# A change to a kernel

A Trainium2 kernel in raw Bass for eight cores. Each change is traced through the code before it is run; then its result is given, and at the end why.

## The inputs

From the reference program:

~~~python
kernel_name = 'mk_seq_postln_d1_jaxref_1024_b865d0'
~~~

The reference program's inputs, by name, type and shape, before any split over the cores:

~~~text
L0_attn_hidden_states: float32 [8, 4096, 1024]
L0_attn_W_qkv: float32 [2048, 1024]
L0_attn_conv_w: float32 [2048, 1, 4]
L0_attn_W_z: float32 [1024, 1024]
L0_attn_W_b: float32 [16, 1024]
L0_attn_W_a: float32 [16, 1024]
L0_attn_dt_bias: float32 [16]
L0_attn_A_log: float32 [16]
L0_attn_norm_weight: float32 [64]
L0_attn_W_out: float32 [1024, 1024]
L0_ffn_w_gate: float32 [4096, 1024]
L0_ffn_w_up: float32 [4096, 1024]
L0_ffn_w_down: float32 [1024, 4096]
~~~

## The kernel

This version passes the check below. Parts that the changes do not touch are left out, as marked.

~~~python
import numpy as np
from contextlib import ExitStack
import concourse.bass as bass
import concourse.mybir as mybir
# ... lines 5 to 11 stand in the diff
D = 1024
NH = 16
NJ = 8
DK = 64
DV = 64
CONV = 2048
INNER = 4096
C = 128
# ... lines 20 to 25 stand in the diff
    NCH = NGR * CPG
    NTT = seq_len // 128
    nc = bass.Bass("TRN2", target_bir_lowering=False)
    x_d = nc.dram_tensor("x", [seq_len, D], F32, kind="ExternalInput").ap()
    wqkv_d = nc.dram_tensor("wqkv", [CONV, D], F32, kind="ExternalInput").ap()
    convw_d = nc.dram_tensor("convw", [CONV, 4], F32, kind="ExternalInput").ap()
    wz_d = nc.dram_tensor("wz", [D, D], F32, kind="ExternalInput").ap()
    wba_d = nc.dram_tensor("wba", [32, D], F32, kind="ExternalInput").ap()
# ... lines 34 to 36 left out
    wout_d = nc.dram_tensor("wout", [D, D], F32, kind="ExternalInput").ap()
    wg_d = nc.dram_tensor("wg", [INNER, D], F32, kind="ExternalInput").ap()
    wu_d = nc.dram_tensor("wu", [INNER, D], F32, kind="ExternalInput").ap()
    wd_d = nc.dram_tensor("wd", [D, INNER], F32, kind="ExternalInput").ap()
    out_d = nc.dram_tensor("out", [seq_len, D], F32, kind="ExternalOutput").ap()
    x1_d = nc.dram_tensor("x1s", [seq_len, D], F32, kind="Internal").ap()
    wdt_d = nc.dram_tensor("wdts", [INNER, D], BF16, kind="Internal").ap()
    bc_d = nc.dram_tensor("bcast", [1, 4096], F32, kind="Internal").ap()
    bc2_d = nc.dram_tensor("bcast2", [1, 64], F32, kind="Internal").ap()
    es = ExitStack()
    def sem(name):
        return es.enter_context(nc.semaphore(name))
    def sbt(name, shape, dt):
        return es.enter_context(nc.sbuf_tensor(name, shape, dt))
    def pst(name, shape, dt):
        return es.enter_context(nc.psum_tensor(name, shape, dt))
# ... lines 53 to 120 left out
    s_om = sem("out_mm")
    s_ov = sem("out_v")
    s_n1 = sem("v_ln_stat")
# ... lines 124 to 163 stand in the diff
    mask_incl = sbt("mask_incl", [128, 128], F32)
    mask_str = sbt("mask_str", [128, 128], F32)
# ... lines 166 to 168 left out
    onecol = sbt("onecol", [128, 1], F32)
    eps5c = sbt("eps5c", [128, 1], F32)
    eps6c = sbt("eps6c", [128, 1], F32)
    cstat = sbt("cstat", [128, 16], F32)
    pbig = pst("pbig", [128, 2048], F32)
    psolA = pst("psolA", [128, 512], F32)
    psolB = pst("psolB", [128, 512], F32)
    psolC = pst("psolC", [128, 512], F32)
    pmisc = pst("pmisc", [128, 512], F32)
    pbbf = pbig[:].bitcast(BF16)
    esA = ExitStack()
    def sA(name, shape, dt):
        return esA.enter_context(nc.sbuf_tensor(name, shape, dt))
# ... lines 182 to 230 left out
    x1t = otm
    esA.close()
# ... lines 233 to 256 stand in the diff
        return qkvs[p0:p0 + 64, oc * 528 + 16 + c0: oc * 528 + 16 + c1]
    def ksl(j, c0, c1):
        oc = 4 + j // 2
        p0 = (j % 2) * 64
        return qkvs[p0:p0 + 64, oc * 528 + 16 + c0: oc * 528 + 16 + c1]
# ... lines 262 to 270 left out
        return pw[:, (2 * i) * 128:(2 * i + 1) * 128]
    def pwo(i):
# ... lines 273 to 287 stand in the diff
        e.dma_start(out=nw_rep[:], in_=nw_d.partition_broadcast(128).squeeze(1)).then_inc(s_ld0, 16)
        n = 0
        for (O, dst, stride) in ((CONV, wqkvT, CONV), (32, wbaT, 32), (D, wzT, D), (D, woutT, D)):
            for r in range(max(1, O // 128)):
# ... lines 292 to 296 left out
                src, w = (stgba, 32) if O == 32 else (stg, 128)
                for ic in range(8):
                    e.dma_start(out=dst[:, ic * stride + r * 128: ic * stride + r * 128 + w],
                                in_=src[:, ic * 128:(ic + 1) * 128], transpose=True).then_inc(s_wt, 16)
            if O == 32:
                for oc in range(16):
                    e.dma_start(out=convw_sb[:, oc * 4:(oc + 1) * 4],
                                in_=convw_d[oc * 128:(oc + 1) * 128, :]).then_inc(s_cw, 16)
# ... lines 305 to 317 left out
    def sync_p1(e, ci):
# ... lines 319 to 323 left out
        e.dma_start(out=bc2_d[0:1, 0:16], in_=Gtm[127:128, :]).then_inc(s_bcW, 16)
        e.wait_ge(s_bcW, 48 * (ci + 1))
        e.wait_ge(s_lam8, ci)
        e.dma_start(out=GCrep[:], in_=bc2_d[0:1, 0:16].partition_broadcast(128).squeeze(1)).then_inc(s_bcG, 16)
    def sync_rep(e, ci, k):
        off = (k // 2) * 2048 + (k % 2) * 1024
        e.wait_ge(s_et, 4 * ci + k)
        e.dma_start(out=repG[:], in_=bc_d[0:1, off:off + 1024].partition_broadcast(128).squeeze(1)).then_inc(s_rg, 16)
# ... lines 332 to 345 left out
    def sync_hn(e, ci):
        tt = ci % CPG
        e.wait_ge(s_om, 2 * ci)
        e.wait_ge(s_og5, ci + 1)
        for ic in range(8):
# ... lines 351 to 353 left out
    def sync_x1(e, ci):
        e.wait_ge(s_n3, ci + 1)
        e.dma_start(out=x1_d[ci * 128:(ci + 1) * 128, :], in_=x1t[:]).then_inc(s_x1s, 16)
# ... lines 357 to 372 left out
                sync_hn(e, ci)
                sync_x1(e, ci)
# ... lines 375 to 410 stand in the diff
        e.affine_select(out=identB[:], in_=identB[:], compare_op=ALU.not_equal, fill=1.0, base=0,
                        pattern=[[-1, 128]], channel_multiplier=1).then_inc(s_gc, 1)
# ... lines 413 to 426 left out
        e.affine_select(out=mask_str[:], in_=mask_str[:], compare_op=ALU.is_gt, fill=NEG, base=0,
# ... lines 428 to 443 left out
    def pool_phase1(e):
        for g in range(NGR):
            t0 = g * GT
            e.wait_ge(s_hnf, 128 * CPG * g)
# ... lines 448 to 482 stand in the diff
            e.wait_ge(s_wt, 128 * 33)
            e.wait_ge(s_vset, 1)
        e.wait_ge(s_apv, 12 * 4 * g)
        for oc in range(16):
            ps = pbig[:, (oc % 4) * 512:((oc % 4) + 1) * 512]
            n = 32 * g + oc
            if n >= 4:
                e.wait_ge(s_qe, n - 3)
            for ic in range(8):
                r = e.matmul(ps, lhsT=wqkvT[:, ic * CONV + oc * 128: ic * CONV + (oc + 1) * 128],
                             rhs=xfm[:, ic * GT:(ic + 1) * GT], start=(ic == 0), stop=(ic == 7))
            r.then_inc(s_qm, 1)
        for oc in range(16):
            ps = pbig[:, (oc % 4) * 512:((oc % 4) + 1) * 512]
            n = 32 * g + 16 + oc
# ... lines 498 to 525 left out
    def pe_p0(e, ci):
# ... lines 527 to 531 left out
        e.transpose(pbig[0:16, 1664:1792], in_=glb[:, tt * 32 + 16:(tt + 1) * 32],
                    identity=identF[:]).then_inc(s_gT, 1)
# ... lines 534 to 579 left out
    def pe_wave(e, ci, w):
# ... lines 581 to 602 left out
        for i, h in enumerate(hs):
            slot = (h // 4) * 2 + (h % 2)
# ... lines 605 to 620 left out
    def pe_out(e, ci):
        e.wait_ge(s_hnf, 128 * (ci + 1))
        e.wait_ge(s_wo, 2 * ci + 2)
        for oc2 in range(2):
# ... lines 625 to 629 left out
            r.then_inc(s_om, 1)
    def pe_phase1(e):
        e.wait_ge(s_gc, 10)
        for g in range(NGR):
# ... lines 634 to 640 left out
            for tt in range(CPG):
# ... lines 642 to 651 left out
                if nx:
                    pe_solve(e, ci + 1, 0)
# ... lines 654 to 726 stand in the diff
        e.memset(eps6c[:], 1e-6)
        e.wait_ge(s_nega, 1)
        e.tensor_scalar(out=negexpA[:], in0=negexpA[:], scalar1=-1.0, scalar2=None,
                        op0=ALU.mult).then_inc(s_nega2, 1)
        e.wait_ge(s_cw, 256)
        e.wait_ge(s_gc, 10)
        for oc in range(16):
            for j in range(4):
                col = (oc * 4 + j) * 128
                e.tensor_scalar(out=diag[:, col:col + 128], in0=identB[:],
                                scalar1=convw_sb[:, oc * 4 + j:oc * 4 + j + 1], scalar2=None, op0=ALU.mult)
# ... lines 738 to 745 left out
    def v_group(e, g):
        for oc in range(16):
            e.wait_ge(s_qm, 32 * g + 16 + oc + 1)
            e.tensor_copy(out=qkvs[:, oc * 528 + 13: oc * 528 + 16],
                          in_=qkvs[:, oc * 528 + 16 + 509: oc * 528 + 16 + 512]).then_inc(s_halo, 1)
        for tt in range(4):
# ... lines 752 to 756 left out
            e.tensor_add(out=sp_t[:], in0=pmisc[:, 16:32], in1=dtb_rep[:]).then_inc(s_ba1, 1)
# ... lines 758 to 764 left out
            e.tensor_scalar(out=lcol, in0=lcol, scalar1=-1.0, scalar2=None, op0=ALU.mult).then_inc(s_ba5, 1)
    def v_p0(e, ci):
# ... lines 767 to 776 left out
        e.tensor_copy(out=Gtm[:], in_=pbig[0:128, 1792:1808]).then_inc(s_gtm, 1)
# ... lines 778 to 841 left out
    def v_wave(e, ci, w):
# ... lines 843 to 871 left out
        for i, h in enumerate(odd):
            slot = (h // 4) * 2 + (h % 2)
            r = e.tensor_copy(out=Sb2[:, slot * DV:(slot + 1) * DV], in_=pmisc[0:128, i * 64:(i + 1) * 64])
        r.then_inc(s_wsb2, 1)
    def v_gate(e, ci):
# ... lines 877 to 882 left out
        e.tensor_reduce(out=sp_t[:], in_=pscr[:].rearrange("p (h d) -> p h d", h=16),
                        axis=AX.X, op=ALU.add).then_inc(s_og3, 1)
# ... lines 885 to 903 left out
    def v_ln(e, ci):
# ... lines 905 to 919 left out
        e.tensor_scalar(out=x1t[:], in0=x1t[:], scalar1=cstat[:, 2:3], scalar2=cstat[:, 6:7],
                        op0=ALU.subtract, op1=ALU.mult).then_inc(s_n3, 1)
    def v_phase1(e):
        v_setup(e)
        for g in range(NGR):
# ... lines 925 to 935 left out
            for tt in range(CPG):
# ... lines 937 to 956 left out
                v_ln(e, ci)
                if nx:
# ... lines 959 to 1127 stand in the diff
        e.wait_ge(s_vset, 1)
        e.wait_ge(s_nega2, 1)
    def s_group(e, g):
        for oc in range(16):
            ps = pbig[:, (oc % 4) * 512:((oc % 4) + 1) * 512]
            e.wait_ge(s_qm, 32 * g + oc + 1)
            if oc == 0:
                e.wait_ge(s_wmm, 2 * 4 * g)
                e.wait_ge(s_ktv, 192 * 4 * g)
            e.activation(out=qkvs[:, oc * 528 + 16: oc * 528 + 16 + GT], in_=ps, func=AF.Identity).then_inc(s_qe, 1)
        for oc in range(16):
            ps = pbig[:, (oc % 4) * 512:((oc % 4) + 1) * 512]
            e.wait_ge(s_qm, 32 * g + 16 + oc + 1)
            e.wait_ge(s_halo, 16 * g + oc + 1)
            e.activation(out=qkvs[:, oc * 528 + 16: oc * 528 + 16 + GT], in_=ps, func=AF.Silu).then_inc(s_qe, 1)
        e.wait_ge(s_og, 4 * g)
        for tt in range(4):
            for zc in range(2):
                ps = psolA[:] if zc == 0 else psolB[:]
                e.wait_ge(s_zm, 8 * g + 2 * tt + zc + 1)
                e.activation(out=zs[:, tt * 1024 + zc * 512: tt * 1024 + (zc + 1) * 512], in_=ps,
                             func=AF.Silu).then_inc(s_ze, 1)
        for tt in range(4):
# ... lines 1151 to 1171 left out
            e.activation(out=sp_t2[:], in_=pmisc[:, 0:16], func=AF.Relu, scale=-1.0).then_inc(s_ba4, 1)
            e.wait_ge(s_ba5, n + 1)
            e.activation(out=btm[:, tt * 16:(tt + 1) * 16], in_=lcol, func=AF.Exp).then_inc(s_ba6, 1)
# ... lines 1175 to 1185 left out
    def s_eh(e, ci, k):
# ... lines 1187 to 1189 left out
        if k < 2:
            if ci >= 2:
                e.wait_ge(s_wu, 2 * (ci - 1))
            dst = par2(Einc, ci, 2048)
        else:
            e.wait_ge(s_sq, 12 * ci)
            dst = Ebs
        e.activation(out=dst[:, h0 * 128:(h0 + 8) * 128], in_=etmp[:], func=AF.Exp).then_inc(s_ex, 1)
    def s_p7(e, ci):
# ... lines 1199 to 1202 left out
        for h in range(NH):
            o = (h // 2) * 128 + (h % 2) * 64
            e.activation(out=xhead(ci, h)[:, 0:64], in_=vtm[:, o:o + 64], func=AF.Identity,
                         scale=btm[:, tt * 16 + h:tt * 16 + h + 1])
# ... lines 1207 to 1215 left out
    def s_wave(e, ci, w):
# ... lines 1217 to 1220 left out
        for i, h in enumerate(hs):
            r = e.activation(out=kbh[:, i * 64:(i + 1) * 64], in_=kslc(ci, h), func=AF.Identity,
                             scale=par2(EGc, ci, NH)[:, h:h + 1])
# ... lines 1224 to 1236 left out
    def s_gate(e, ci):
# ... lines 1238 to 1244 left out
        e.activation(out=sp_t2[:], in_=sp_t2[:], func=AF.Exp, scale=-0.5).then_inc(s_og4, 1)
    def s_ln(e, ci):
# ... lines 1247 to 1249 left out
        e.activation(out=cstat[:, 6:7], in_=cstat[:, 6:7], func=AF.Exp, scale=-0.5).then_inc(s_n2, 1)
    def s_phase1(e):
        s_setup(e)
        for g in range(NGR):
# ... lines 1254 to 1261 left out
            for tt in range(CPG):
# ... lines 1263 to 1276 left out
                    s_solve(e, ci + 1, 0)
                s_ln(e, ci)
# ... lines 1279 to 1312 stand in the diff
            def _(e):
                sync_phase1(e)
                sync_ffn_weights(e)
                sync_ffn(e)
            @blk.gpsimd
# ... lines 1318 to 1324 stand in the diff
                v_phase1(e)
                v_ffn_weights(e)
# ... lines 1327 to 1368 left out
~~~

## The check

Each version is built for the chip and then run in the instruction-level simulator with its race detector on. The run must end, and the outputs must be finite and agree with the reference within bounds. A version can fail by a data race, a semaphore race, a deadlock, NaN or inf, wrong values, a read of memory that it has not written, or a refusal by the build. The simulator fills memory that was never written with NaN and refuses most reads of bytes that still belong to an earlier tile.

## Change 1, to the kernel above

~~~diff
--- before.py
+++ after.py
@@ -5,7 +5,7 @@
 from concourse.bass_utils import run_bass_kernel_spmd
 F32 = mybir.dt.float32
 BF16 = mybir.dt.bfloat16
-I32 = mybir.dt.int32
+F8 = mybir.dt.float8e4
 AF = mybir.ActivationFunctionType
 ALU = mybir.AluOpType
 AX = mybir.AxisListType
@@ -20,6 +20,7 @@
 GT = 512
 LN8 = float(np.log(8.0))
 NEG = -1e30
+MAGIC = 12582912.0
 def build_nc(seq_len=4096):
     NGR = seq_len // GT
     CPG = GT // C
@@ -124,40 +125,37 @@
     s_n2 = sem("s_ln_rs")
     s_n3 = sem("v_ln_out")
     s_x1s = sem("x1_stored")
-    s_vB = sem("v_sgs0")
-    s_amq = [sem("am_ld0"), sem("am_ld1")]
+    s_amq = [sem("am_ld0"), sem("am_ld1"), sem("am_ld2")]
     s_ams = sem("am_abs")
-    s_amv = sem("am_acc")
+    s_amv = sem("am_rowsum")
     s_amt = sem("am_total_mm")
-    s_amc = sem("am_total_v")
-    s_amw = sem("am_total_st")
-    s_aml = sem("am_total_ld")
     s_srep = sem("v_srep")
-    s_twq = [sem("tw_ld0"), sem("tw_ld1")]
+    s_twq = [sem("tw_ld0"), sem("tw_ld1"), sem("tw_ld2")]
+    s_twa = sem("tw_low")
     s_tw = sem("tw_tern")
     s_twm = sem("tw_transposed")
     s_twc = sem("tw_copied")
-    s_tdq = sem("td_ld")
-    s_td = sem("td_tern")
-    s_tdm = sem("td_transposed")
-    s_tdc = sem("td_copied")
-    s_tds = sem("td_stored")
-    s_wd = [sem("wd_ld0"), sem("wd_ld1"), sem("wd_ld2")]
-    s_x1 = [sem("x1_ld0"), sem("x1_ld1")]
+    s_x1 = [sem("x1_ld0"), sem("x1_ld1"), sem("x1_ld2")]
+    s_xqy = sem("v_xq_scaled")
     s_xq = sem("v_xq")
     s_xqm = sem("xq_transposed")
-    s_xqf = sem("v_xqfm")
-    s_gu = sem("gu_mm")
+    s_xqf = sem("xq_copied")
+    s_g = sem("gate_mm")
+    s_u = sem("up_mm")
     s_sil = sem("s_silu")
     s_h = sem("v_h")
+    s_hmx = sem("v_hmax")
+    s_sc = sem("v_hscale")
+    s_ya = sem("s_hq_scaled")
     s_hq = sem("v_hq")
     s_hqm = sem("hq_transposed")
-    s_hqf = sem("v_hqfm")
+    s_hqf = sem("hq_copied")
     s_dn = sem("down_mm")
-    s_pv = sem("v_post")
-    s_ps = sem("s_post")
+    s_pr = sem("v_resid")
+    s_pv = sem("v_stats")
+    s_ps = sem("p_rstd")
     s_po = sem("v_out")
-    s_o = sem("out_stored")
+    s_o = [sem("out_stored0"), sem("out_stored1")]
     identB = sbt("identB", [128, 128], BF16)
     ishB = sbt("ishB", [128, 128], BF16)
     identF = sbt("identF", [128, 128], F32)
@@ -233,24 +231,36 @@
     esB = ExitStack()
     def sB(name, shape, dt):
         return esB.enter_context(nc.sbuf_tensor(name, shape, dt))
-    wgT = sB("wgT", [128, 8 * INNER], BF16)
-    wuT = sB("wuT", [128, 8 * INNER], BF16)
-    wdk = sB("wdk", [128, 3 * 2048], BF16)
-    tfh = sB("tfh", [128, 1024], F32)
-    x1g = sB("x1g", [128, 2 * 1024], F32)
+    wg8 = sB("wg8", [128, 8 * INNER], F8)
+    wu8 = sB("wu8", [128, 8 * INNER], F8)
+    wd8 = sB("wd8", [128, 32 * D], F8)
+    sgs = sB("sgs", [128, 32], F32)
+    srep = sB("srep", [128, 16], F32)
+    ones = sB("ones", [128, 128], F32)
+    esW = ExitStack()
+    def sW(name, shape, dt):
+        return esW.enter_context(nc.sbuf_tensor(name, shape, dt))
+    wst = [sW("wst%d" % i, [128, 4096], F32) for i in range(3)]
+    wlo = sW("wlo", [128, 4096], BF16)
+    wtn = [sW("wtn%d" % i, [128, 4096], BF16) for i in range(2)]
+    esW.close()
+    x1g = [sB("x1g%d" % i, [128, 1024], F32) for i in range(3)]
+    xqy = sB("xqy", [128, 1024], F32)
     xq = sB("xq", [128, 1024], BF16)
     xqfm = sB("xqfm", [128, 2 * 1024], BF16)
+    sil = sB("sil", [128, 2 * 512], F32)
     h2 = sB("h2", [128, 4096], F32)
-    hqfm = sB("hqfm", [128, 2 * 4096], BF16)
-    sgs = sB("sgs", [128, 8], F32)
-    srep = sB("srep", [128, 8], F32)
-    scl = sB("scl", [128, 24], F32)
-    ot2 = sB("ot2", [128, 1024], F32)
-    tscr = sB("tscr", [128, 4096], BF16)
-    hq = tscr
+    hmx = sB("hmx", [128, 8], F32)
+    hq = sB("hq", [128, 4096], BF16)
+    hqfm = sB("hqfm", [128, 4096], BF16)
+    xsc = sB("xsc", [128, 8], F32)
+    hsc = sB("hsc", [128, 8], F32)
+    ot = [sB("ot%d" % i, [128, 1024], F32) for i in range(2)]
+    bst = sB("bst", [128, 12], F32)
+    lnv = sB("lnv", [128, 8], F32)
+    mgc = sB("mgc", [128, 1], F32)
+    mhalf = sB("mhalf", [128, 1], F32)
     esB.close()
-    hqf32 = hqfm[:].bitcast(F32)[:, 0:4096]
-    wstage = [h2[:], hqf32]
     def qsl(j, c0, c1):
         oc = j // 2
         p0 = (j % 2) * 64
@@ -273,15 +283,19 @@
         return pw[:, (2 * i + 1) * 128:(2 * i + 2) * 128]
     def hcol(buf, h):
         return buf[:, h * 128:(h + 1) * 128]
-    AM = ([(wg_d, 0)] * 8) + ([(wu_d, 1)] * 8) + ([(wd_d.rearrange("a (n b) -> (a n) b", b=1024), 2)] * 8)
-    def am_src(n):
-        wv = AM[n][0]
+    def w_src(n):
         r = n % 8
-        return wv[r * 512:(r + 1) * 512, :].rearrange("(a p) b -> p a b", p=128)
-    def tw_src(n):
-        wv = wg_d if n < 8 else wu_d
+        if n < 16:
+            wv = wg_d if n < 8 else wu_d
+            return wv[r * 512:(r + 1) * 512, :].rearrange("(a p) b -> p a b", p=128)
+        return wd_d[r * 128:(r + 1) * 128, :].rearrange("p (a b) -> p a b", a=4)
+    def w_dst(n, q):
         r = n % 8
-        return wv[r * 512:(r + 1) * 512, :].rearrange("(a p) b -> p a b", p=128)
+        if n < 16:
+            wv = wg8 if n < 8 else wu8
+            row = (r * 4 + q) * 128
+            return wv[:].rearrange("p (i o) -> p i o", i=8)[:, :, row:row + 128]
+        return wd8[:].rearrange("p (k o) -> p k o", k=32)[:, 8 * q:8 * q + 8, r * 128:(r + 1) * 128]
     def sync_weights(e):
         e.dma_start(out=dtb_rep[:], in_=dtb_d.partition_broadcast(128).squeeze(1)).then_inc(s_ld0, 16)
         e.dma_start(out=negexpA[:], in_=alog_d.partition_broadcast(128).squeeze(1)).then_inc(s_ld0, 16)
@@ -375,36 +389,28 @@
     def sync_ffn_weights(e):
         e.wait_ge(s_x1s, 16 * NCH)
         e.wait_ge(s_om, 2 * NCH)
-        for n in range(0, 24, 2):
-            e.wait_ge(s_ams, max(0, n - 1))
-            e.dma_start(out=h2[:].rearrange("p (a b) -> p a b", a=4), in_=am_src(n)).then_inc(s_amq[0], 16)
-        e.wait_ge(s_amc, 1)
-        e.dma_start(out=bc2_d[0:1, 32:35], in_=sgs[0:1, 4:7]).then_inc(s_amw, 16)
-        e.wait_ge(s_amw, 16)
-        e.dma_start(out=srep[:, 0:3], in_=bc2_d[0:1, 32:35].partition_broadcast(128).squeeze(1)).then_inc(s_aml, 16)
-        e.wait_ge(s_ams, 24)
-        for n in range(0, 16, 2):
-            e.wait_ge(s_tw, max(0, n - 1))
-            e.dma_start(out=h2[:].rearrange("p (a b) -> p a b", a=4), in_=tw_src(n)).then_inc(s_twq[0], 16)
-        e.wait_ge(s_tw, 16)
-        for r in range(8):
-            e.wait_ge(s_td, r)
-            e.dma_start(out=h2[:], in_=wd_d[r * 128:(r + 1) * 128, :]).then_inc(s_tdq, 16)
-            e.wait_ge(s_tdc, r + 1)
-            e.dma_start(out=wdt_d[:, r * 128:(r + 1) * 128].rearrange("(a p) b -> p a b", p=128),
-                        in_=hqfm[:, 0:4096].rearrange("p (a b) -> p a b", a=32)).then_inc(s_tds, 16)
+        for n in range(24):
+            if n >= 3:
+                e.wait_ge(s_ams, n - 2)
+            e.dma_start(out=wst[n % 3][:].rearrange("p (a b) -> p a b", a=4), in_=w_src(n)).then_inc(s_amq[n % 3], 16)
+        for n in range(24):
+            e.wait_ge(s_ams, 22 + min(2, n))
+            if n >= 3:
+                e.wait_ge(s_tw, n - 2)
+            e.dma_start(out=wst[n % 3][:].rearrange("p (a b) -> p a b", a=4), in_=w_src(n)).then_inc(s_twq[n % 3], 16)
     def sync_ffn(e):
-        for ti in range(NTT + 1):
-            if ti < NTT:
-                if ti >= 2:
-                    e.wait_ge(s_po, ti - 1)
-                e.dma_start(out=x1g[:, (ti % 2) * 1024:(ti % 2) * 1024 + 1024],
-                            in_=x1_d[ti * 128:(ti + 1) * 128, :]).then_inc(s_x1[ti % 2], 16)
-            if ti >= 1:
-                pi = ti - 1
-                e.wait_ge(s_po, pi + 1)
-                e.dma_start(out=out_d[pi * 128:(pi + 1) * 128, :], in_=ot2[:]).then_inc(s_o, 16)
-        e.wait_ge(s_o, 16 * NTT)
+        e.wait_ge(s_twm, 96)
+        for t in range(NTT + 2):
+            if t < NTT:
+                if t >= 3:
+                    e.wait_ge(s_pr, t - 2)
+                e.dma_start(out=x1g[t % 3][:], in_=x1_d[t * 128:(t + 1) * 128, :]).then_inc(s_x1[t % 3], 16)
+            if t >= 2:
+                p = t - 2
+                e.wait_ge(s_po, p + 1)
+                e.dma_start(out=out_d[p * 128:(p + 1) * 128, :], in_=ot[p % 2][:]).then_inc(s_o[p % 2], 16)
+        e.wait_ge(s_o[0], 16 * (NTT // 2))
+        e.wait_ge(s_o[1], 16 * (NTT // 2))
     def pool_setup(e):
         e.memset(identB[:], 0.0).then_inc(s_gc, 1)
         e.wait_ge(s_gc, 1)
@@ -448,35 +454,11 @@
             for tt in range(4):
                 e.dma_start(out=xbst[:, tt * 1024:(tt + 1) * 1024],
                             in_=x_d[t0 + tt * 128: t0 + (tt + 1) * 128, :]).then_inc(s_xb, 16)
-    def pool_ffn_weights(e):
-        e.wait_ge(s_x1s, 16 * NCH)
-        e.wait_ge(s_om, 2 * NCH)
-        for n in range(1, 24, 2):
-            e.wait_ge(s_ams, max(0, n - 1))
-            e.dma_start(out=hqf32.rearrange("p (a b) -> p a b", a=4), in_=am_src(n)).then_inc(s_amq[1], 16)
-        e.wait_ge(s_ams, 24)
-        for n in range(1, 16, 2):
-            e.wait_ge(s_tw, max(0, n - 1))
-            e.dma_start(out=hqf32.rearrange("p (a b) -> p a b", a=4), in_=tw_src(n)).then_inc(s_twq[1], 16)
-    def pool_wd(e, grp):
-        par = (grp % 3) * 2048
-        e.dma_start(out=wdk[:, par:par + 2048].rearrange("p (a b) -> p a b", a=2),
-                    in_=wdt_d[grp * 256:(grp + 1) * 256, :].rearrange("(a p) b -> p a b", p=128)
-                    ).then_inc(s_wd[grp % 3], 16)
     def pool_ffn(e):
-        e.wait_ge(s_tds, 128)
-        e.wait_ge(s_twm, 16)
-        for pi in range(NTT):
-            e.wait_ge(s_dn, 16 * pi)
-            for grp in range(3):
-                pool_wd(e, grp)
-            for grp in range(13):
-                e.wait_ge(s_dn, 16 * pi + grp + 1)
-                pool_wd(e, grp + 3)
-    def wd_loaded(pi, grp):
-        slot = grp % 3
-        per = (6, 5, 5)[slot]
-        return 16 * (pi * per + grp // 3 + 1)
+        for p in range(NTT):
+            e.wait_ge(s_pv, p + 1)
+            e.tensor_tensor(out=lnv[:, 4 + p % 2:5 + p % 2], in0=lnv[:, 2 + p % 2:3 + p % 2], in1=mhalf[:],
+                            op=ALU.pow).then_inc(s_ps, 1)
     def pe_group(e, g):
         e.wait_ge(s_xf, 512 * (g + 1))
         if g == 0:
@@ -654,73 +636,86 @@
                     pe_solve(e, ci + 1, 1)
     def pe_ffn_weights(e):
         e.wait_ge(s_x1s, 16 * NCH)
-        e.wait_ge(s_amv, 24)
-        e.matmul(pmisc[0:1, 0:3], lhsT=onecol[:], rhs=sgs[:, 0:3], start=True, stop=True).then_inc(s_amt, 1)
-        for n in range(16):
+        e.wait_ge(s_amv, 1)
+        e.matmul(pmisc[:, 0:3], lhsT=ones[:], rhs=sgs[:, 24:27], start=True, stop=True).then_inc(s_amt, 1)
+        e.wait_ge(s_srep, 1)
+        for n in range(24):
             e.wait_ge(s_tw, n + 1)
-            e.wait_ge(s_twc, n)
-            for s_ in range(32):
-                r = e.transpose(pbbf[:, s_ * 128:(s_ + 1) * 128], in_=tscr[:, s_ * 128:(s_ + 1) * 128],
-                                identity=identB[:])
-            r.then_inc(s_twm, 1)
-        for n in range(8):
-            e.wait_ge(s_td, n + 1)
-            e.wait_ge(s_twc, 16)
-            e.wait_ge(s_tdc, n)
-            for kk in range(32):
-                r = e.transpose(pbbf[:, kk * 128:(kk + 1) * 128], in_=tscr[:, kk * 128:(kk + 1) * 128],
-                                identity=identB[:])
-            r.then_inc(s_tdm, 1)
-        e.wait_ge(s_tdc, 8)
-    def pe_down(e, pi):
-        e.wait_ge(s_hqf, pi + 1)
-        e.wait_ge(s_po, pi)
-        for grp in range(16):
-            par = (grp % 3) * 2048
-            e.wait_ge(s_wd[grp % 3], wd_loaded(pi, grp))
-            for a in range(2):
-                kk = grp * 2 + a
-                for oc in range(2):
-                    r = e.matmul(psolA[:] if oc == 0 else psolB[:],
-                                 lhsT=hqfm[:, (pi % 2) * 4096 + kk * 128:(pi % 2) * 4096 + (kk + 1) * 128],
-                                 rhs=wdk[:, par + a * 1024 + oc * 512: par + a * 1024 + (oc + 1) * 512],
-                                 start=(kk == 0), stop=(kk == 31))
-            r.then_inc(s_dn, 1)
+            for q in range(4):
+                f = 4 * n + q
+                if f >= 4:
+                    e.wait_ge(s_twc, f - 3)
+                for i in range(8):
+                    r = e.transpose(pbbf[:, q * 1024 + i * 128: q * 1024 + (i + 1) * 128],
+                                    in_=wtn[n % 2][:, q * 1024 + i * 128: q * 1024 + (i + 1) * 128],
+                                    identity=identB[:])
+                r.then_inc(s_twm, 1)
+    TB = [psolC[:].bitcast(BF16), pmisc[:].bitcast(BF16)]
+    def pe_xt(e, t):
+        e.wait_ge(s_xq, t + 1)
+        if t >= 1:
+            e.wait_ge(s_hqf, 4 * (t - 1))
+        for ic in range(8):
+            r = e.transpose(TB[0][:, ic * 128:(ic + 1) * 128], in_=xq[:, ic * 128:(ic + 1) * 128], identity=identB[:])
+        r.then_inc(s_xqm, 1)
+    def pe_ht(e, t, q):
+        e.wait_ge(s_hq, 4 * t + q + 1)
+        if q >= 2:
+            e.wait_ge(s_hqf, 4 * t + q - 1)
+        elif q == 0:
+            e.wait_ge(s_xqf, min(t + 2, NTT))
+        else:
+            e.wait_ge(s_hqf, 4 * t)
+        for i in range(8):
+            kk = 8 * q + i
+            r = e.transpose(TB[q % 2][:, i * 128:(i + 1) * 128], in_=hq[:, kk * 128:(kk + 1) * 128],
+                            identity=identB[:])
+        r.then_inc(s_hqm, 1)
+    def pe_gu(e, t, cc):
+        n = 8 * t + cc
+        xb = (t % 2) * 1024
+        psg = pbig[:, ((2 * cc) % 4) * 512:(((2 * cc) % 4) + 1) * 512]
+        psu = pbig[:, ((2 * cc + 1) % 4) * 512:(((2 * cc + 1) % 4) + 1) * 512]
+        if n >= 2:
+            e.wait_ge(s_sil, n - 1)
+        for ic in range(8):
+            r = e.matmul(psg, lhsT=xqfm[:, xb + ic * 128: xb + (ic + 1) * 128],
+                         rhs=wg8[:, ic * INNER + cc * 512: ic * INNER + (cc + 1) * 512],
+                         start=(ic == 0), stop=(ic == 7))
+        r.then_inc(s_g, 1)
+        if n >= 2:
+            e.wait_ge(s_h, n - 1)
+        for ic in range(8):
+            r = e.matmul(psu, lhsT=xqfm[:, xb + ic * 128: xb + (ic + 1) * 128],
+                         rhs=wu8[:, ic * INNER + cc * 512: ic * INNER + (cc + 1) * 512],
+                         start=(ic == 0), stop=(ic == 7))
+        r.then_inc(s_u, 1)
+    def pe_down(e, t):
+        e.wait_ge(s_pr, t)
+        for kk in range(32):
+            if kk % 8 == 0:
+                e.wait_ge(s_hqf, 4 * t + kk // 8 + 1)
+            for oc in range(2):
+                r = e.matmul(psolA[:] if oc == 0 else psolB[:], lhsT=hqfm[:, kk * 128:(kk + 1) * 128],
+                             rhs=wd8[:, kk * 1024 + oc * 512: kk * 1024 + (oc + 1) * 512],
+                             start=(kk == 0), stop=(kk == 31))
+        r.then_inc(s_dn, 1)
     def pe_ffn(e):
-        for ti in range(NTT + 1):
-            if ti >= 1:
-                pe_down(e, ti - 1)
-            if ti < NTT:
-                xb = (ti % 2) * 1024
-                e.wait_ge(s_xq, ti + 1)
-                e.wait_ge(s_xqf, ti)
-                for ic in range(8):
-                    r = e.transpose(psolC[:].bitcast(BF16)[:, ic * 128:(ic + 1) * 128],
-                                    in_=xq[:, ic * 128:(ic + 1) * 128], identity=identB[:])
-                r.then_inc(s_xqm, 1)
-                e.wait_ge(s_xqf, ti + 1)
-                for cc in range(8):
-                    psg = pbig[:, ((2 * cc) % 4) * 512:(((2 * cc) % 4) + 1) * 512]
-                    psu = pbig[:, ((2 * cc + 1) % 4) * 512:(((2 * cc + 1) % 4) + 1) * 512]
-                    if cc >= 2:
-                        e.wait_ge(s_h, 8 * ti + cc - 1)
-                    elif ti >= 1:
-                        e.wait_ge(s_hqf, ti)
-                    for ic in range(8):
-                        e.matmul(psg, lhsT=xqfm[:, xb + ic * 128: xb + (ic + 1) * 128],
-                                 rhs=wgT[:, ic * INNER + cc * 512: ic * INNER + (cc + 1) * 512],
-                                 start=(ic == 0), stop=(ic == 7))
-                    for ic in range(8):
-                        r = e.matmul(psu, lhsT=xqfm[:, xb + ic * 128: xb + (ic + 1) * 128],
-                                     rhs=wuT[:, ic * INNER + cc * 512: ic * INNER + (cc + 1) * 512],
-                                     start=(ic == 0), stop=(ic == 7))
-                    r.then_inc(s_gu, 1)
-                e.wait_ge(s_hq, ti + 1)
-                e.wait_ge(s_h, 8 * ti + 8)
-                for kk in range(32):
-                    r = e.transpose(pbbf[:, kk * 128:(kk + 1) * 128], in_=hq[:, kk * 128:(kk + 1) * 128],
-                                    identity=identB[:])
-                r.then_inc(s_hqm, 1)
+        e.wait_ge(s_twc, 96)
+        pe_xt(e, 0)
+        for t in range(NTT):
+            e.wait_ge(s_xqf, t + 1)
+            for cc in range(8):
+                pe_gu(e, t, cc)
+                if t >= 1 and cc < 4:
+                    pe_ht(e, t - 1, cc)
+                if t + 1 < NTT and cc == 5:
+                    pe_xt(e, t + 1)
+            if t >= 1:
+                pe_down(e, t - 1)
+        for q in range(4):
+            pe_ht(e, NTT - 1, q)
+        pe_down(e, NTT - 1)
     def v_setup(e):
         e.memset(onecol[:], 1.0)
         e.memset(eps5c[:], 1e-5)
@@ -959,169 +954,118 @@
                     v_solve(e, ci + 1, 1)
     def v_ffn_weights(e):
         e.wait_ge(s_x1s, 16 * NCH)
-        e.memset(sgs[:], 0.0).then_inc(s_vB, 1)
+        e.memset(ones[:], 1.0)
+        e.memset(mgc[:], MAGIC)
+        e.memset(mhalf[:], -0.5)
+        e.wait_ge(s_ams, 24)
+        e.tensor_reduce(out=sgs[:, 24:27], in_=sgs[:, 0:24].rearrange("p (w n) -> p w n", w=3),
+                        axis=AX.X, op=ALU.add).then_inc(s_amv, 1)
+        e.wait_ge(s_amt, 1)
+        e.tensor_scalar(out=srep[:, 0:3], in0=pmisc[:, 0:3], scalar1=1.0 / (INNER * D), scalar2=1e-5,
+                        op0=ALU.mult, op1=ALU.max)
+        e.drain()
+        e.tensor_scalar(out=srep[:, 3:6], in0=srep[:, 0:3], scalar1=0.5, scalar2=None, op0=ALU.mult)
+        e.tensor_scalar(out=srep[:, 6:9], in0=srep[:, 0:3], scalar1=-0.5, scalar2=None,
+                        op0=ALU.mult).then_inc(s_srep, 1)
+        e.wait_ge(s_srep, 1)
         for n in range(24):
-            col = AM[n][1]
-            e.wait_ge(s_ams, n + 1)
-            if n > 0:
-                e.wait_ge(s_amv, n)
-            e.tensor_add(out=sgs[:, col:col + 1], in0=sgs[:, col:col + 1],
-                         in1=sgs[:, 3 + n % 2:4 + n % 2]).then_inc(s_amv, 1)
-        e.wait_ge(s_amt, 1)
-        e.tensor_copy(out=sgs[0:1, 4:7], in_=pmisc[0:1, 0:3]).then_inc(s_amc, 1)
-        e.wait_ge(s_aml, 16)
-        e.tensor_scalar(out=srep[:, 0:3], in0=srep[:, 0:3], scalar1=1.0 / (INNER * D), scalar2=1e-5,
-                        op0=ALU.mult, op1=ALU.max)
-        e.drain()
-        e.reciprocal(out=srep[:, 3:6], in_=srep[:, 0:3]).then_inc(s_srep, 1)
-        e.wait_ge(s_srep, 1)
-        for n in range(16):
-            dst, sc = (wgT, 3) if n < 8 else (wuT, 4)
-            src = wstage[n % 2]
-            r4 = n % 8
-            e.wait_ge(s_twq[n % 2], 16 * (n // 2 + 1))
-            e.wait_ge(s_twm, n)
-            e.tensor_scalar(out=tscr[:], in0=src, scalar1=srep[:, sc:sc + 1], scalar2=0.5,
-                            op0=ALU.mult, op1=ALU.is_gt)
-            e.tensor_scalar(out=wdk[:, 0:4096], in0=src, scalar1=srep[:, sc:sc + 1], scalar2=-0.5,
-                            op0=ALU.mult, op1=ALU.is_lt)
-            e.drain()
-            e.tensor_sub(out=tscr[:], in0=tscr[:], in1=wdk[:, 0:4096]).then_inc(s_tw, 1)
-            e.wait_ge(s_twm, n + 1)
-            for a in range(4):
-                for ic in range(8):
-                    o = ic * INNER + (r4 * 4 + a) * 128
-                    r = e.tensor_copy(out=dst[:, o:o + 128], in_=pbbf[:, (a * 8 + ic) * 128:(a * 8 + ic + 1) * 128])
-            r.then_inc(s_twc, 1)
-        for n in range(8):
-            e.wait_ge(s_tdq, 16 * (n + 1))
-            e.wait_ge(s_tdm, n)
-            e.tensor_scalar(out=tscr[:], in0=h2[:], scalar1=srep[:, 5:6], scalar2=0.5, op0=ALU.mult, op1=ALU.is_gt)
-            e.tensor_scalar(out=hqfm[:, 4096:8192], in0=h2[:], scalar1=srep[:, 5:6], scalar2=-0.5,
-                            op0=ALU.mult, op1=ALU.is_lt)
-            e.drain()
-            e.tensor_sub(out=tscr[:], in0=tscr[:], in1=hqfm[:, 4096:8192]).then_inc(s_td, 1)
-            e.wait_ge(s_tdm, n + 1)
-            e.wait_ge(s_tds, 16 * n)
-            for kk in range(32):
-                r = e.tensor_copy(out=hqfm[:, kk * 128:(kk + 1) * 128], in_=pbbf[:, kk * 128:(kk + 1) * 128])
-            r.then_inc(s_tdc, 1)
-        e.wait_ge(s_tds, 128)
-    def v_xquant(e, ti):
-        scb = 12 * (ti % 2)
-        xsl = x1g[:, (ti % 2) * 1024:(ti % 2) * 1024 + 1024]
-        tq1 = hqfm[:].bitcast(I32)[:, (ti % 2) * 2048:(ti % 2) * 2048 + 2048]
-        e.wait_ge(s_x1[ti % 2], 16 * (ti // 2 + 1))
-        e.wait_ge(s_xqm, ti)
-        if ti >= 2:
-            e.wait_ge(s_dn, 16 * (ti - 1))
-        e.drain()
-        e.tensor_reduce(out=scl[:, scb:scb + 1], in_=xsl, axis=AX.X, op=ALU.max, apply_absolute_value=True)
-        e.drain()
-        e.tensor_scalar(out=scl[:, scb:scb + 1], in0=scl[:, scb:scb + 1], scalar1=1e-5, scalar2=None, op0=ALU.max)
-        e.drain()
-        e.reciprocal(out=scl[:, scb + 1:scb + 2], in_=scl[:, scb:scb + 1])
-        e.drain()
-        e.tensor_scalar(out=scl[:, scb + 1:scb + 2], in0=scl[:, scb + 1:scb + 2], scalar1=127.0, scalar2=None,
-                        op0=ALU.mult)
-        e.tensor_scalar(out=scl[:, scb + 2:scb + 3], in0=scl[:, scb:scb + 1], scalar1=1.0 / 127.0, scalar2=None,
-                        op0=ALU.mult)
-        e.drain()
-        e.tensor_mul(out=scl[:, scb + 3:scb + 4], in0=scl[:, scb + 2:scb + 3], in1=srep[:, 0:1])
-        e.tensor_mul(out=scl[:, scb + 4:scb + 5], in0=scl[:, scb + 2:scb + 3], in1=srep[:, 1:2])
-        e.drain()
-        e.tensor_scalar(out=tq1[:, 0:1024], in0=xsl, scalar1=scl[:, scb + 1:scb + 2], scalar2=512.5,
-                        op0=ALU.mult, op1=ALU.add)
-        e.drain()
-        e.scalar_tensor_tensor(out=tfh[:], in0=xsl, scalar=scl[:, scb + 1:scb + 2], in1=tq1[:, 0:1024],
-                               op0=ALU.mult, op1=ALU.subtract)
-        e.drain()
-        e.tensor_scalar(out=tfh[:], in0=tfh[:], scalar1=-512.5, scalar2=-1.0, op0=ALU.is_lt, op1=ALU.mult)
-        e.drain()
-        e.scalar_tensor_tensor(out=xq[:], in0=tfh[:], scalar=-512.0, in1=tq1[:, 0:1024],
-                               op0=ALU.add, op1=ALU.add).then_inc(s_xq, 1)
-    def v_mid(e, ti):
-        scb = 12 * (ti % 2)
-        tq1 = hqfm[:].bitcast(I32)[:, (ti % 2) * 2048:(ti % 2) * 2048 + 2048]
-        e.wait_ge(s_xqm, ti + 1)
-        for ic in range(8):
-            r = e.tensor_copy(out=xqfm[:, (ti % 2) * 1024 + ic * 128:(ti % 2) * 1024 + (ic + 1) * 128],
-                              in_=psolC[:].bitcast(BF16)[:, ic * 128:(ic + 1) * 128])
-        r.then_inc(s_xqf, 1)
-        for cc in range(8):
-            psu = pbig[:, ((2 * cc + 1) % 4) * 512:(((2 * cc + 1) % 4) + 1) * 512]
-            e.wait_ge(s_sil, 8 * ti + cc + 1)
-            e.scalar_tensor_tensor(out=h2[:, cc * 512:(cc + 1) * 512], in0=psu, scalar=scl[:, scb + 4:scb + 5],
-                                   in1=ot2[:, (cc % 2) * 512:(cc % 2) * 512 + 512],
-                                   op0=ALU.mult, op1=ALU.mult).then_inc(s_h, 1)
-        e.wait_ge(s_hqm, ti)
-        e.drain()
-        e.tensor_reduce(out=scl[:, scb + 5:scb + 6], in_=h2[:], axis=AX.X, op=ALU.max, apply_absolute_value=True)
-        e.drain()
-        e.tensor_scalar(out=scl[:, scb + 5:scb + 6], in0=scl[:, scb + 5:scb + 6], scalar1=1e-5, scalar2=None,
-                        op0=ALU.max)
-        e.drain()
-        e.reciprocal(out=scl[:, scb + 6:scb + 7], in_=scl[:, scb + 5:scb + 6])
-        e.drain()
-        e.tensor_scalar(out=scl[:, scb + 6:scb + 7], in0=scl[:, scb + 6:scb + 7], scalar1=127.0, scalar2=None,
-                        op0=ALU.mult)
-        for w2 in range(4):
-            hsl = h2[:, w2 * 1024:(w2 + 1) * 1024]
-            e.drain()
-            e.tensor_scalar(out=tq1[:, 0:1024], in0=hsl, scalar1=scl[:, scb + 6:scb + 7], scalar2=512.5,
-                            op0=ALU.mult, op1=ALU.add)
-            e.drain()
-            e.scalar_tensor_tensor(out=tfh[:], in0=hsl, scalar=scl[:, scb + 6:scb + 7], in1=tq1[:, 0:1024],
-                                   op0=ALU.mult, op1=ALU.subtract)
-            e.drain()
-            e.tensor_scalar(out=tfh[:], in0=tfh[:], scalar1=-512.5, scalar2=-1.0, op0=ALU.is_lt, op1=ALU.mult)
-            e.drain()
-            r = e.scalar_tensor_tensor(out=hq[:, w2 * 1024:(w2 + 1) * 1024], in0=tfh[:], scalar=-512.0,
-                                       in1=tq1[:, 0:1024], op0=ALU.add, op1=ALU.add)
-        r.then_inc(s_hq, 1)
-        e.drain()
-        e.scalar_tensor_tensor(out=scl[:, scb + 7:scb + 8], in0=scl[:, scb + 5:scb + 6], scalar=1.0 / 127.0,
-                               in1=srep[:, 2:3], op0=ALU.mult, op1=ALU.mult)
-        e.wait_ge(s_hqm, ti + 1)
-        for kk in range(32):
-            r = e.tensor_copy(out=hqfm[:, (ti % 2) * 4096 + kk * 128:(ti % 2) * 4096 + (kk + 1) * 128],
-                              in_=pbbf[:, kk * 128:(kk + 1) * 128])
-        r.then_inc(s_hqf, 1)
-    def v_post(e, pi):
-        scb = 12 * (pi % 2)
-        pxb = (pi % 2) * 1024
-        e.wait_ge(s_dn, 16 * (pi + 1))
-        e.drain()
-        e.wait_ge(s_o, 16 * pi)
-        e.scalar_tensor_tensor(out=ot2[:, 0:512], in0=psolA[:], scalar=scl[:, scb + 7:scb + 8],
-                               in1=x1g[:, pxb: pxb + 512], op0=ALU.mult, op1=ALU.add)
-        e.scalar_tensor_tensor(out=ot2[:, 512:1024], in0=psolB[:], scalar=scl[:, scb + 7:scb + 8],
-                               in1=x1g[:, pxb + 512: pxb + 1024], op0=ALU.mult, op1=ALU.add)
-        e.drain()
-        e.scalar_tensor_tensor(out=h2[:, 0:1024], in0=ot2[:], scalar=1.0, in1=ot2[:], op0=ALU.mult, op1=ALU.mult)
-        e.drain()
-        e.tensor_reduce(out=scl[:, scb + 8:scb + 9], in_=ot2[:], axis=AX.X, op=ALU.add)
-        e.tensor_reduce(out=scl[:, scb + 9:scb + 10], in_=h2[:, 0:1024], axis=AX.X, op=ALU.add)
-        e.drain()
-        e.tensor_scalar(out=scl[:, scb + 8:scb + 9], in0=scl[:, scb + 8:scb + 9], scalar1=1.0 / D, scalar2=None,
-                        op0=ALU.mult)
-        e.tensor_scalar(out=scl[:, scb + 9:scb + 10], in0=scl[:, scb + 9:scb + 10], scalar1=1.0 / D, scalar2=None,
-                        op0=ALU.mult)
-        e.drain()
-        e.tensor_mul(out=scl[:, scb + 10:scb + 11], in0=scl[:, scb + 8:scb + 9], in1=scl[:, scb + 8:scb + 9])
-        e.drain()
-        e.tensor_sub(out=scl[:, scb + 9:scb + 10], in0=scl[:, scb + 9:scb + 10],
-                     in1=scl[:, scb + 10:scb + 11]).then_inc(s_pv, 1)
-        e.wait_ge(s_ps, pi + 1)
-        e.tensor_scalar(out=ot2[:], in0=ot2[:], scalar1=scl[:, scb + 8:scb + 9], scalar2=scl[:, scb + 11:scb + 12],
+            m = n // 8
+            e.wait_ge(s_twq[n % 3], 16 * (n // 3 + 1))
+            e.wait_ge(s_tw, n)
+            e.tensor_scalar(out=wlo[:], in0=wst[n % 3][:], scalar1=srep[:, 6 + m:7 + m], scalar2=None,
+                            op0=ALU.is_lt).then_inc(s_twa, 1)
+            e.wait_ge(s_twa, n + 1)
+            if n >= 2:
+                e.wait_ge(s_twm, 4 * (n - 1))
+            e.scalar_tensor_tensor(out=wtn[n % 2][:], in0=wst[n % 3][:], scalar=srep[:, 3 + m:4 + m], in1=wlo[:],
+                                   op0=ALU.is_gt, op1=ALU.subtract).then_inc(s_tw, 1)
+    def v_xquant(e, t):
+        src = x1g[t % 3]
+        e.wait_ge(s_x1[t % 3], 16 * (t // 3 + 1))
+        if t >= 1:
+            e.wait_ge(s_sil, 8 * t)
+        e.drain()
+        e.tensor_reduce(out=xsc[:, 0:1], in_=src[:], axis=AX.X, op=ALU.max, apply_absolute_value=True)
+        e.drain()
+        e.tensor_scalar(out=xsc[:, 1:2], in0=xsc[:, 0:1], scalar1=1e-5, scalar2=1.0 / 127.0, op0=ALU.max, op1=ALU.mult)
+        e.drain()
+        e.reciprocal(out=xsc[:, 2:3], in_=xsc[:, 1:2])
+        e.tensor_mul(out=xsc[:, 4 + 2 * (t % 2):5 + 2 * (t % 2)], in0=xsc[:, 1:2], in1=srep[:, 0:1])
+        e.tensor_mul(out=xsc[:, 5 + 2 * (t % 2):6 + 2 * (t % 2)], in0=xsc[:, 1:2], in1=srep[:, 1:2])
+        e.drain()
+        e.tensor_scalar(out=xqy[:], in0=src[:], scalar1=xsc[:, 2:3], scalar2=MAGIC, op0=ALU.mult,
+                        op1=ALU.add).then_inc(s_xqy, 1)
+        e.wait_ge(s_xqy, t + 1)
+        e.wait_ge(s_xqm, t)
+        e.tensor_scalar(out=xq[:], in0=xqy[:], scalar1=-MAGIC, scalar2=None, op0=ALU.add).then_inc(s_xq, 1)
+    def v_h(e, t, cc):
+        n = 8 * t + cc
+        psu = pbig[:, ((2 * cc + 1) % 4) * 512:(((2 * cc + 1) % 4) + 1) * 512]
+        e.wait_ge(s_u, n + 1)
+        e.wait_ge(s_sil, n + 1)
+        if t >= 1 and cc == 0:
+            e.wait_ge(s_hq, 4 * t)
+        e.scalar_tensor_tensor(out=h2[:, cc * 512:(cc + 1) * 512], in0=psu,
+                               scalar=xsc[:, 5 + 2 * (t % 2):6 + 2 * (t % 2)],
+                               in1=sil[:, (cc % 2) * 512:(cc % 2) * 512 + 512],
+                               op0=ALU.mult, op1=ALU.mult).then_inc(s_h, 1)
+        e.wait_ge(s_h, n + 1)
+        e.tensor_reduce(out=hmx[:, cc:cc + 1], in_=h2[:, cc * 512:(cc + 1) * 512], axis=AX.X, op=ALU.max,
+                        apply_absolute_value=True).then_inc(s_hmx, 1)
+    def v_hquant(e, t):
+        e.wait_ge(s_hmx, 8 * t + 8)
+        e.tensor_reduce(out=hsc[:, 0:1], in_=hmx[:], axis=AX.X, op=ALU.max)
+        e.drain()
+        e.tensor_scalar(out=hsc[:, 1:2], in0=hsc[:, 0:1], scalar1=1e-5, scalar2=1.0 / 127.0, op0=ALU.max, op1=ALU.mult)
+        e.drain()
+        e.reciprocal(out=hsc[:, 2:3], in_=hsc[:, 1:2]).then_inc(s_sc, 1)
+        e.tensor_mul(out=hsc[:, 4 + t % 2:5 + t % 2], in0=hsc[:, 1:2], in1=srep[:, 2:3])
+        if t >= 1:
+            e.wait_ge(s_hqm, 4 * t)
+        for q in range(4):
+            e.wait_ge(s_ya, 4 * t + q + 1)
+            e.tensor_scalar(out=hq[:, q * 1024:(q + 1) * 1024], in0=h2[:, q * 1024:(q + 1) * 1024],
+                            scalar1=-MAGIC, scalar2=None, op0=ALU.add).then_inc(s_hq, 1)
+    def v_post(e, p):
+        o = ot[p % 2]
+        e.wait_ge(s_dn, p + 1)
+        if p >= 2:
+            e.wait_ge(s_o[p % 2], 16 * (p // 2))
+            e.wait_ge(s_po, p - 1)
+        e.scalar_tensor_tensor(out=o[:, 0:512], in0=psolA[:], scalar=hsc[:, 4 + p % 2:5 + p % 2],
+                               in1=x1g[p % 3][:, 0:512], op0=ALU.mult, op1=ALU.add)
+        e.scalar_tensor_tensor(out=o[:, 512:1024], in0=psolB[:], scalar=hsc[:, 4 + p % 2:5 + p % 2],
+                               in1=x1g[p % 3][:, 512:1024], op0=ALU.mult, op1=ALU.add).then_inc(s_pr, 1)
+        e.wait_ge(s_pr, p + 1)
+        e.bn_stats(out=bst[:, 0:6], in_=o[:, 0:512])
+        e.bn_stats(out=bst[:, 6:12], in_=o[:, 512:1024])
+        e.drain()
+        e.bn_aggr(out=lnv[:, 0:2], in_=bst[:])
+        e.drain()
+        e.tensor_copy(out=lnv[:, 6 + p % 2:7 + p % 2], in_=lnv[:, 0:1])
+        e.tensor_scalar(out=lnv[:, 2 + p % 2:3 + p % 2], in0=lnv[:, 1:2], scalar1=1e-5, scalar2=None,
+                        op0=ALU.add).then_inc(s_pv, 1)
+    def v_norm(e, p):
+        o = ot[p % 2]
+        e.wait_ge(s_ps, p + 1)
+        e.tensor_scalar(out=o[:], in0=o[:], scalar1=lnv[:, 6 + p % 2:7 + p % 2], scalar2=lnv[:, 4 + p % 2:5 + p % 2],
                         op0=ALU.subtract, op1=ALU.mult).then_inc(s_po, 1)
     def v_ffn(e):
-        for ti in range(NTT + 1):
-            if ti < NTT:
-                v_xquant(e, ti)
-                v_mid(e, ti)
-            if ti >= 1:
-                v_post(e, ti - 1)
+        e.wait_ge(s_twm, 96)
+        v_xquant(e, 0)
+        for t in range(NTT):
+            for cc in range(8):
+                v_h(e, t, cc)
+                if cc == 1 and t >= 2:
+                    v_norm(e, t - 2)
+                if cc == 3 and t + 1 < NTT:
+                    v_xquant(e, t + 1)
+            v_hquant(e, t)
+            if t >= 1:
+                v_post(e, t - 1)
+        v_norm(e, NTT - 2)
+        v_post(e, NTT - 1)
+        v_norm(e, NTT - 1)
     def s_setup(e):
         e.wait_ge(s_ld0, 48)
         e.activation(out=negexpA[:], in_=negexpA[:], func=AF.Exp).then_inc(s_nega, 1)
@@ -1279,34 +1223,43 @@
                 if nx:
                     s_solve(e, ci + 1, 1)
     def s_ffn_weights(e):
-        e.wait_ge(s_vB, 1)
+        e.wait_ge(s_x1s, 16 * NCH)
         for n in range(24):
-            e.wait_ge(s_amq[n % 2], 16 * (n // 2 + 1))
-            if n >= 2:
-                e.wait_ge(s_amv, n - 1)
+            e.wait_ge(s_amq[n % 3], 16 * (n // 3 + 1))
             e.wait_ge(s_ams, n)
-            e.activation(out=tscr[:], in_=wstage[n % 2], func=AF.Abs,
-                         accum_out=sgs[:, 3 + n % 2:4 + n % 2]).then_inc(s_ams, 1)
+            e.activation(out=wtn[0][:], in_=wst[n % 3][:], func=AF.Abs, accum_out=sgs[:, n:n + 1]).then_inc(s_ams, 1)
+        for n in range(24):
+            for q in range(4):
+                e.wait_ge(s_twm, 4 * n + q + 1)
+                e.activation(out=w_dst(n, q), in_=pbbf[:, q * 1024:(q + 1) * 1024].rearrange("p (i o) -> p i o", i=8),
+                             func=AF.Copy, saturate=False).then_inc(s_twc, 1)
+    def a_xt(e, t):
+        e.wait_ge(s_xqm, t + 1)
+        e.activation(out=xqfm[:, (t % 2) * 1024:(t % 2) * 1024 + 1024], in_=TB[0], func=AF.Copy).then_inc(s_xqf, 1)
+    def a_ht(e, t, q):
+        e.wait_ge(s_hqm, 4 * t + q + 1)
+        e.activation(out=hqfm[:, q * 1024:(q + 1) * 1024], in_=TB[q % 2], func=AF.Copy).then_inc(s_hqf, 1)
     def s_ffn(e):
-        for ti in range(NTT + 1):
-            if ti < NTT:
-                scb = 12 * (ti % 2)
-                e.wait_ge(s_o, 16 * max(0, ti - 1))
-                for cc in range(8):
-                    psg = pbig[:, ((2 * cc) % 4) * 512:(((2 * cc) % 4) + 1) * 512]
-                    e.wait_ge(s_gu, 8 * ti + cc + 1)
-                    if 8 * ti + cc >= 2:
-                        e.wait_ge(s_h, 8 * ti + cc - 1)
-                    e.activation(out=ot2[:, (cc % 2) * 512:(cc % 2) * 512 + 512], in_=psg, func=AF.Silu,
-                                 scale=scl[:, scb + 3:scb + 4]).then_inc(s_sil, 1)
-            if ti >= 1:
-                pscb = 12 * ((ti - 1) % 2)
-                e.wait_ge(s_pv, ti)
-                e.activation(out=scl[:, pscb + 11:pscb + 12], in_=scl[:, pscb + 9:pscb + 10], func=AF.Ln,
-                             bias=eps5c[:, 0:1])
-                e.drain()
-                e.activation(out=scl[:, pscb + 11:pscb + 12], in_=scl[:, pscb + 11:pscb + 12], func=AF.Exp,
-                             scale=-0.5).then_inc(s_ps, 1)
+        a_xt(e, 0)
+        for t in range(NTT):
+            for cc in range(8):
+                n = 8 * t + cc
+                psg = pbig[:, ((2 * cc) % 4) * 512:(((2 * cc) % 4) + 1) * 512]
+                e.wait_ge(s_g, n + 1)
+                if n >= 2:
+                    e.wait_ge(s_h, n - 1)
+                e.activation(out=sil[:, (cc % 2) * 512:(cc % 2) * 512 + 512], in_=psg, func=AF.Silu,
+                             scale=xsc[:, 4 + 2 * (t % 2):5 + 2 * (t % 2)]).then_inc(s_sil, 1)
+                if t >= 1 and cc < 4:
+                    a_ht(e, t - 1, cc)
+                if t + 1 < NTT and cc == 5:
+                    a_xt(e, t + 1)
+            e.wait_ge(s_sc, t + 1)
+            for q in range(4):
+                e.activation(out=h2[:, q * 1024:(q + 1) * 1024], in_=h2[:, q * 1024:(q + 1) * 1024], func=AF.Identity,
+                             scale=hsc[:, 2:3], bias=mgc[:, 0:1]).then_inc(s_ya, 1)
+        for q in range(4):
+            a_ht(e, NTT - 1, q)
     with es:
         with nc.Block() as blk:
             @blk.sync
@@ -1318,7 +1271,6 @@
             def _(e):
                 pool_setup(e)
                 pool_phase1(e)
-                pool_ffn_weights(e)
                 pool_ffn(e)
             @blk.vector
             def _(e):
~~~

### Trace

1. The diff, hunk by hunk.
 - Constants: `I32` goes; `F8` and `MAGIC = 12582912.0` come.
 - Semaphores: am/tw queues become triples; `s_gu` splits into `s_g`/`s_u`; several are added; `s_o` becomes a pair.
 - SBUF: `wg8`, `wu8`, `wd8` in fp8. `wst` ×3, `wlo` and `wtn` ×2 sit in `esW`, closed before `x1g` … `mhalf` are allocated.
 - `w_src`, `w_dst`: weight views for load and transposed store.
 - Sync: two 24-trip weight loads, then x1 loads and output stores.
 - Pool: weight loads removed; one `pow` per tile on `lnv`.
 - PE: ternary transposes through `pbig`; FFN pipelined over `psolA/B/C`, `pmisc` and `pbig`.
 - Vector: weight ternarising, `v_xquant`, `v_h`, `v_hquant`, `v_post`, `v_norm`.
 - Scalar: abs sums, PSUM evacuation, silu, `xqfm`/`hqfm` copies, scaling of `h2`.
 - Block: `pool_ffn_weights` call removed.

2. Are the removed waits orphaned? `s_vB`, `s_amc`, `s_aml`, `s_td*`, `s_wd`, `s_gu` lose both waiters and incrementers in the printed lines. `s_ffn_weights` now starts on `s_x1s, 16 * NCH`.

3. Can the abs loop reuse `wst` too early? For n=3, sync waits `s_ams, 1`, so abs 0 has read slot 0. For n=23 it waits 21, so abs 20 has read slot 2. Each slot has its own DMA semaphore, and at most one DMA per slot is in flight. In the second loop, n=0 waits 22 (abs 21, slot 0), n=1 waits 23 and n=2 waits 24. From n=3, `s_tw, n - 2` means ternary n-3 is done. The slots are safe.

4. Is the total right? `accum_out=sgs[:, n:n + 1]` fills 24 columns, all before `e.wait_ge(s_ams, 24)`. The reduce gives columns 24:27, one per weight. The fp32 `ones` matmul spreads the sums over 128 partitions of `pmisc`, so each row of `srep` holds the mean, its half and its negative half. Vector waits `s_amt` before reading.

5. Does the ternary loop close? At n=0 vector waits `s_twq[0]` 16, writes `wlo`, waits `s_twa` 1, and forms (w > half) − (w < −half). At n=2 it overwrites `wtn[0]` after `s_twm, 4`, which is all of tile 0's transposes. PE transpose f=4 waits `s_twc, 1`, the evacuation of bank 0. The last trip, n=23, needs `s_twm` 88 and ends with `s_twm` 96 and `s_twc` 96. `w_dst` puts input block i at `i*INNER+row` and, for down, block 8q+i at `(8q+i)*1024 + r*128`, matching the matmul slices. This phase completes.

6. Are the new operands legal? Pool's `pow` uses only SBUF. Matmuls pair bf16 `lhsT` with fp8 `rhs`, and one `activation` takes `saturate=False`; the Trainium skill does not say whether the builder accepts these, so no verdict rests on them. The bf16 transposes fill whole banks at unit step, the form that the Trainium skill's PSUM page says lands correctly.

7. Who writes `mgc` and `mhalf` last? Both are memset at the head of `v_ffn_weights`, yet are allocated after `esW.close()`. Bytes from the `esW` base: x1g 12288, xqy 4096, xq 2048, xqfm 4096, sil 4096, h2 16384, hmx 32, hq 8192, hqfm 8192, xsc 32, hsc 32, ot 8192, bst 48, lnv 32, giving about 67760. `wtn[1]` covers 65536 to 73728 (3×16384 + 8192 + 8192 onward). If freed space is reused in stack order, as closing `esW` intends, ternary n=1 overwrites both constants. MAGIC and −0.5 would then be ternary bit pairs. Their first reader is `bias=mgc[:, 0:1]`, behind `s_sc`, so whether that is reached must be tested.

8. FFN start, t=0. PE passes `s_twc, 96` and runs `pe_xt(0)` after `s_xq` 1. Vector's `v_xquant(0)` has no `s_sil` wait, as t is 0. Scalar's `a_xt(0)` raises `s_xqf` to 1. The prologue runs.

9. Now the first tile's cc loop, counting `s_h` and `s_sil`. PE at n waits `s_sil, n - 1` and `s_h, n - 1`. Scalar at n waits `s_h, n - 1`. Vector's `v_h` waits `s_u, n + 1` and `s_sil, n + 1`, then raises `s_h`.
 - n=0 and n=1 need nothing earlier; `s_sil` reaches 2, `s_h` reaches 2.
 - n=2 needs `s_h` 1, n=3 needs 2; vector completes cc=3 with `s_h` = 4.

10. After cc=3 vector runs `if cc == 3 and t + 1 < NTT: v_xquant(e, t + 1)`. Inside, the argument is 1, so the line is `e.wait_ge(s_sil, 8 * t)` with t=1: it wants `s_sil` ≥ 8. Can scalar get there while vector stands still?
 - n=4 needs `s_h` 3, met; `s_sil` 5.
 - n=5 needs `s_h` 4, met; `s_sil` 6.
 - n=6 needs `e.wait_ge(s_h, n - 1)`, that is 5. Only `v_h(0, 4)` raises `s_h` to 5, and it stands behind `v_xquant(1)` on vector.
 So `s_sil` stops at 6 and vector waits for 8.

11. Could anything else raise these counts? `s_sil` is incremented only in `s_ffn`'s silu, `s_h` only in `v_h`. PE stops at cc=6 on its up half at the latest, needing `s_h` 5. After cc=5 it also enters `pe_xt(1)`, which waits `s_xq, 2`, raised only at the end of `v_xquant(1)`; scalar, after silu 5, enters `a_xt(1)` and waits `s_xqm, 2`. So scalar halts there even before n=6. Vector holds PE and scalar, and they hold vector. `NTT` is a multiple of 4, so `t + 1 < NTT` is true at t=0.

12. Correction to step 7's rank: `s_sc` comes from `v_hquant(0)`, which vector never reaches. The lost constants are therefore never read.

13. The remaining places, briefly. `hqfm` overwritten by `a_ht(t)` follows the transposes of t, which PE issues after `pe_down(t-1)`; PE matmuls complete in program order. TB[0] reuse in `pe_ht` q=0 is closed by `s_xqf, min(t + 2, NTT)`, and for the last tile by the `s_hqf` waits of `pe_down(NTT - 2)`. `ot[p % 2]` is guarded by `s_o[p % 2], 16 * (p // 2)`. None can act before the stop.

14. Weighing. The weight phase reads as ordered. The circular wait is certain on every schedule: vector wants `s_sil` 8 in `v_xquant(1)` while scalar can issue at most six silus without `v_h(0, 4)`. It comes before the overwritten constants could be read. The forecast is a deadlock in the first FFN tile.

Verdict before the run: it deadlocks (chance of passing: 3 in 100).

### Result

The version deadlocked.

~~~text
DeadlockException: Deadlock detected!
simulate(): machine quiescent with 5 timeline(s) still parked — deadlock:
  Core 0: DVE waits for ACT, ACT waits for PE, PE waits for DVE.
  Core 0: DVE is stuck at I-18785 (EventSemaphore, just before kernel.py:988): s_silu (Sem197) is 6 and must be >= 8. ACT I-30222 (Activation, kernel.py:1251) would add 1, but comes 4 instructions after I-30218, where ACT is stuck; 249 more instructions would add to it.
  Core 0: ACT is stuck at I-30218 (EventSemaphore, just before kernel.py:1238): xq_transposed (Sem193) is 1 and must be >= 2. PE I-51205 (Matmult, kernel.py:659) would add 1, but comes 9 instructions after I-51196, where PE is stuck; 30 more instructions would add to it.
  Core 0: PE is stuck at I-51196 (EventSemaphore, just before kernel.py:659): v_xq (Sem192) is 1 and must be >= 2. DVE I-18798 (TensorScalarPtr, kernel.py:1000) would add 1, but comes 13 instructions after I-18785, where DVE is stuck; 30 more instructions would add to it.
  Core 0: SP is stuck at I-2200 (EventSemaphore, just before kernel.py:411): v_out (Sem209) is 0 and must be >= 1. DVE I-18929 (TensorScalarPtr, kernel.py:1051) would add 1, but comes 144 instructions after I-18785, where DVE is stuck; 31 more instructions would add to it.
  Core 0: PL is stuck at I-2456 (EventSemaphore, just before kernel.py:460): v_stats (Sem207) is 0 and must be >= 1. DVE I-18916 (TensorScalarPtr, kernel.py:1046) would add 1, but comes 131 instructions after I-18785, where DVE is stuck; 31 more instructions would add to it.
~~~

## Trying a fix

Step 10: `s_silu` stays at 6 below 8; ACT waits for `xq_transposed` 2, PE for `v_xq` 2. The `xsc` scales alternate, so only tile t-2's silus need waiting for: `8 * (t - 1)`. Step 7: `mgc` and `mhalf` need bytes outside `esW`, before its allocations.

~~~diff
--- before.py
+++ after.py
@@ -238,4 +238,6 @@
     srep = sB("srep", [128, 16], F32)
     ones = sB("ones", [128, 128], F32)
+    mgc = sB("mgc", [128, 1], F32)
+    mhalf = sB("mhalf", [128, 1], F32)
     esW = ExitStack()
     def sW(name, shape, dt):
@@ -259,6 +261,4 @@
     bst = sB("bst", [128, 12], F32)
     lnv = sB("lnv", [128, 8], F32)
-    mgc = sB("mgc", [128, 1], F32)
-    mhalf = sB("mhalf", [128, 1], F32)
     esB.close()
     def qsl(j, c0, c1):
@@ -984,5 +984,5 @@
         e.wait_ge(s_x1[t % 3], 16 * (t // 3 + 1))
         if t >= 1:
-            e.wait_ge(s_sil, 8 * t)
+            e.wait_ge(s_sil, 8 * (t - 1))
         e.drain()
         e.tensor_reduce(out=xsc[:, 0:1], in_=src[:], axis=AX.X, op=ALU.max, apply_absolute_value=True)
~~~

`v_xquant(1)` now waits for 0, and `v_xquant(t + 1)` for `8 * t`, which `v_h` of tile t-1 has already required. The moved constants add only a few bytes beside the staging buffers and survive the ternary loop. The remaining FFN waits recount without a cycle. Unproven parts are the fp8 matmuls, Pool's `pow`, the `bn_aggr` layout and same-engine ordering, none of which the stopped run carried to an output. Chance of passing: 77 in 100.

The patched version passed the check.

The run confirms that the ring is gone and that the outputs agree with the reference; the patched version was not run on a chip. The patch cures the fault and gives up no overlap. The new count adds no order, since `v_h` of tile t-1 already waited for it, so dropping the wait would do as well. No run tested the move of `mgc` and `mhalf` alone, so its need is not proven.

## Why change 1 failed

Each engine's queue runs its waits in order, so a wait must not need a count that depends on work behind it in its own queue. The messages show that fault: DVE's next increment of `v_xq` comes 13 instructions behind its own wait for `s_silu` 8, and that count needs ACT, which needs PE, which needs this increment. Before the change, `v_xquant(e, ti)` held no silu wait and stood ahead of the whole of `v_mid(e, ti)`, never inside a tile's cc loop.

A chip would hang too, since the same semaphore waits form the circle there (not run).

The trace in hindsight. Steps 10 and 11 decided it, and both hold.

Step 6's doubt is partly settled: the build took the fp8 `rhs` and `saturate=False`, and the patched version's outputs agreed with the reference in the simulator. What the chip does stays open.

Step 7's second fault recounts: `mgc` begins at about byte 67760, inside `wtn[1]` at 65536 to 73728. It rests on freed space being reused in stack order, which no run isolates. The patched version lacks it, since it allocates `mgc` and `mhalf` before `esW`.

To carry over. When a stage for the next tile is moved into the middle of the current tile's loop, run its semaphore wait with the next tile's index, and check that the count it asks for does not need steps queued behind it on the same engine.
